# Layer-1 reuse of the low parts of adjacency units through DRAM, with the seven-product scheme widened from seven to nine units per block

A Trainium2 kernel in raw Bass, reviewed for correctness before it was run.

## The reference

~~~python
import numpy as np
import jax
import jax.numpy as jnp
def _softmax(x, axis=-1):
    return jax.nn.softmax(x, axis=axis)
def _gelu(x):
    return jax.nn.gelu(x, approximate=True)
def _silu(x):
    return jax.nn.silu(x)
def _sigmoid(x):
    return jax.nn.sigmoid(x)
def _layernorm(x, axis=-1, eps=1e-05):
    m = jnp.mean(x, axis=axis, keepdims=True)
    v = jnp.var(x, axis=axis, keepdims=True)
    return (x - m) / jnp.sqrt(v + eps)
def _scatter_add(tgt, idx, src, axis=0):
    return tgt.at[idx].add(src)
def _segment_sum(src, seg, n):
    return jax.ops.segment_sum(src, seg, n)
kernel_name = 'mk_adj_resnorm_d2_adj_r2_35a902'
def setup_inputs(seed: int=0):
    np.random.seed(seed)
    _w = jnp.asarray
    def _rec_inputs():
        import jax
        import jax.numpy as jnp
        _gk = jax.random.key(seed)
        x = 7.22e-05 + 1 * jax.random.normal(jax.random.fold_in(_gk, 1), (4096, 256), jnp.float32)
        _w = (1.0 + jnp.arange(4096, dtype=jnp.float32)) ** (-0.5)
        _w = _w / _w.mean()
        _pij = jnp.clip(0.00390625 * _w[:, None] * _w[None, :], 0.0, 1.0)
        _a = jax.random.uniform(jax.random.fold_in(_gk, 2), (4096, 4096)) < _pij
        _a = jnp.logical_or(_a, jnp.eye(4096, dtype=bool))
        _af = _a.astype(jnp.float32)
        _af = _af * jax.random.uniform(jax.random.fold_in(_gk, 3), (4096, 4096), jnp.float32, 0.05, 1)
        adj = _af
        return (x, adj)
    x, adj = _rec_inputs()
    def _L0_gnn_setup():
        import jax, jax.numpy as jnp
        import numpy as np
        N = 8192
        F_IN = 256
        F_OUT = 256
        key = jax.random.key(seed)
        k = jax.random.split(key, 6)
        h = jax.random.normal(k[0], (N, F_IN), dtype=jnp.float32)
        adj = jax.random.uniform(k[1], (N, N), dtype=jnp.float32)
        W_neigh = jax.random.normal(k[2], (F_OUT, F_IN), dtype=jnp.float32) * (1.0 / np.sqrt(F_IN))
        b_neigh = jax.random.normal(k[3], (F_OUT,), dtype=jnp.float32) * 0.01
        W_self = jax.random.normal(k[4], (F_OUT, F_IN), dtype=jnp.float32) * (1.0 / np.sqrt(F_IN))
        b_self = jax.random.normal(k[5], (F_OUT,), dtype=jnp.float32) * 0.01
        return {'h': h, 'adj': adj, 'W_neigh': W_neigh, 'b_neigh': b_neigh, 'W_self': W_self, 'b_self': b_self}
    _L0_gnn_all = _L0_gnn_setup()
    _L0_gnn_in = {k: v for k, v in _L0_gnn_all.items() if k in ('W_neigh', 'b_neigh', 'W_self', 'b_self')}
    del _L0_gnn_all
    def _L1_gnn_setup():
        import jax, jax.numpy as jnp
        import numpy as np
        N = 4096
        DIN = 256
        DOUT = 256
        key = jax.random.key(seed)
        k1, k2, k3 = jax.random.split(key, 3)
        x = jax.random.normal(k1, (N, DIN), dtype=jnp.float32)
        adj = jax.random.uniform(k2, (N, N), dtype=jnp.float32)
        W = jax.random.normal(k3, (DIN, DOUT), dtype=jnp.float32) * (1.0 / np.sqrt(DIN))
        b = jnp.zeros((DOUT,), dtype=jnp.float32)
        return {'x': x, 'adj': adj, 'W': W, 'b': b}
    _L1_gnn_all = _L1_gnn_setup()
    _L1_gnn_in = {k: v for k, v in _L1_gnn_all.items() if k in ('W', 'b')}
    del _L1_gnn_all
    return {'x': x, 'adj': adj, 'L0_gnn_W_neigh': _L0_gnn_in['W_neigh'], 'L0_gnn_b_neigh': _L0_gnn_in['b_neigh'], 'L0_gnn_W_self': _L0_gnn_in['W_self'], 'L0_gnn_b_self': _L0_gnn_in['b_self'], 'L1_gnn_W': _L1_gnn_in['W'], 'L1_gnn_b': _L1_gnn_in['b']}
def reference(x, adj, L0_gnn_W_neigh, L0_gnn_b_neigh, L0_gnn_W_self, L0_gnn_b_self, L1_gnn_W, L1_gnn_b):
    import jax
    import jax.numpy as jnp
    def _L0_gnn_ref(h, adj, W_neigh, b_neigh, W_self, b_self):
        import jax, jax.numpy as jnp
        import numpy as np
        N = 8192
        F_IN = 256
        F_OUT = 256
        deg = jnp.sum(adj, axis=1, keepdims=True) + 1e-05
        adj_norm = adj / deg
        h_neigh = adj_norm @ h
        out = h_neigh @ W_neigh.T + b_neigh + h @ W_self.T + b_self
        return jax.nn.relu(out)
    def _L1_gnn_ref(x, adj, W, b):
        import jax, jax.numpy as jnp
        import numpy as np
        N = 4096
        DIN = 256
        DOUT = 256
        rowsum = adj.sum(axis=1)
        d_inv_sqrt = jnp.where(rowsum > 0, rowsum ** (-0.5), 0.0)
        normalized_adj = d_inv_sqrt[:, None] * adj * d_inv_sqrt[None, :]
        support = normalized_adj @ x
        out = support @ W + b
        return jax.nn.relu(out)
    x = _layernorm(x + _L0_gnn_ref(x, adj, L0_gnn_W_neigh, L0_gnn_b_neigh, L0_gnn_W_self, L0_gnn_b_self), axis=-1)
    x = _layernorm(x + _L1_gnn_ref(x, adj, L1_gnn_W, L1_gnn_b), axis=-1)
    return x
_drawn_inputs = setup_inputs
def setup_inputs(seed=0):
    import zlib
    import numpy as np
    out = dict(_drawn_inputs(seed))
    spreads = {'L1_gnn_b': (0.0, 0.1)}
    factors = {'L0_gnn_b_neigh': 8.0, 'L0_gnn_b_self': 8.0}
    for name, (base, spread) in spreads.items():
        noise = np.random.default_rng([zlib.crc32(name.encode()), seed]).standard_normal(out[name].shape)
        drawn = base * np.exp(spread * noise) if base else spread * noise
        out[name] = jnp.asarray(drawn.astype(out[name].dtype))
    for name, factor in factors.items():
        out[name] = (out[name] * factor).astype(out[name].dtype)
    return out
~~~

## The kernel before

This version passed the check below.

Parts that the change does not touch are left out, as marked.

~~~python
import numpy as np
import concourse.bass as bass
from concourse import mybir
from contextlib import ExitStack
N = 4096
F = 256
P = 128
FH = F // P
JT = N // P
IB = 512
NB = N // IB
TB = IB // P
UJ = 2
NU = JT // UJ
UW = UJ * IB
RING = 4
XC = 4
WHOLE = XC // UJ
ZOWN = JT - TB
HB = IB // 2
HT = TB // 2
TAIL = NU - RING
WARM = 10
SU = (1, 5, 7, 9, 11, 12, 13)
NS = len(SU)
SRING = 3
T_AT = XC + FH
T_UNITS = (4, 6, 9, 11)
S_AT = T_AT + 2 * NS
QP = 32
QS = IB // QP
EPS_DEG = 1e-5
EPS_NORM = 1e-5
TINY = 1e-35
def build(nc, x_nat, xt_in, adj_in, wn_in, bn_in, ws_in, bs_in, w1_in, b1_in, out):
    f32 = mybir.dt.float32
    f32r = mybir.dt.float32r
    bf16 = mybir.dt.bfloat16
    ALU = mybir.AluOpType
    ACT = mybir.ActivationFunctionType
    AX = mybir.AxisListType
    ctx = ExitStack()
    with ctx:
        def sb(name, shape, dt=f32):
            return ctx.enter_context(nc.sbuf_tensor(name, shape, dt))
        def sem(name):
            return ctx.enter_context(nc.semaphore(name))
        x1_dram = nc.dram_tensor("x1_scratch", [NB, TB, P, F], f32, kind="Internal").ap()
        xs = sb("xs", [P, JT, 2, F], f32r)
        zs = sb("zs", [P, ZOWN, 2, F], f32r)
        raw = sb("raw", [P, RING, UW])
        hi = sb("hi", [P, RING, UW], f32r)
        lo = sb("lo", [P, RING, UW], f32r)
        acc = sb("acc", [P, 2, UW])
        st_hi = sb("st_hi", [P, FH, IB], f32r)
        st_lo = sb("st_lo", [P, FH, IB], f32r)
        xt = sb("xt_sb", [P, FH, IB])
        wn = sb("wn_sb", [P, 2, FH, F], f32r)
        ws = sb("ws_sb", [P, 2, FH, F], f32r)
        w1_hi, w1_lo = xs[:, TB:TB + FH, 0, :], xs[:, TB:TB + FH, 1, :]
        res = sb("res", [P, TB, F])
        tt = sb("tt", [P, TB, F])
        bias0 = sb("bias0", [P, F])
        bias1 = sb("bias1", [P, F])
        unit_mat = sb("unit_mat", [P, P + 3 * QP], bf16)
        block_sums = sb("block_sums", [P, 2 * QS])
        sum_parts = sb("sum_parts", [P, 3, QS], bf16)
        row_sums = sb("row_sums", [P, TB])
        ones = sb("ones", [P, 1])
        marks = sb("marks", [P, 3])
        root_in = sb("root_in", [P, 2 * TB])
        root = sb("root", [P, 2 * TB])
        inv_root = sb("inv_root", [P, 2 * TB])
# ... lines 74 to 78 left out
        d_cur = sb("d_cur", [P, TB])
        stats = sb("stats", [P, TB, 6])
        mv = sb("mv", [P, TB, 2])
        sums = sb("sums", [P, TB])
        nmean = sb("nmean", [P, TB])
        squares = sb("squares", [P, TB])
        nmr = sb("nmr", [P, TB])
        eps = sb("eps", [P, 1])
        ps_main = [ctx.enter_context(nc.psum_tensor(f"ps_main{i}", [P, FH, IB], f32)) for i in range(2)]
        ps_epi = ctx.enter_context(nc.psum_tensor("ps_epi", [P, TB, 2 * F], f32))
        raw_full = [sem(f"raw_full{s}") for s in range(RING)]
        x_first_full = sem("x_first_full")
        warm_set = sem("warm_set")
        part_ready, late_ready = sem("part_ready"), sem("late_ready")
        x_full = [sem(f"x_full{s}") for s in range(2)]
        wn_full, ws_full, w1_full, bias_full = sem("wn_full"), sem("ws_full"), sem("w1_full"), sem("bias_full")
        xt_full, res_full = sem("xt_full"), sem("res_full")
        z_joined, t_chain, t_ready = sem("z_joined"), sem("t_chain"), sem("t_ready")
        th_ready, tl_ready = sem("th_ready"), sem("tl_ready")
        s_chain, s_ready = sem("s_chain"), sem("s_ready")
        sh_ready, sl_ready = sem("sh_ready"), sem("sl_ready")
        own_ready = sem("own_ready")
        own_zeroed, u_chain, c_ready = sem("own_zeroed"), sem("u_chain"), sem("c_ready")
        tt_stored = sem("tt_stored")
        ones_set = sem("ones_set")
        xh_ready, xl_ready = sem("xh_ready"), sem("xl_ready")
        wh_ready, wl_ready = sem("wh_ready"), sem("wl_ready")
        xth_ready, xtl_ready = sem("xth_ready"), sem("xtl_ready")
        h_ready, l_ready, acc_done = sem("h_ready"), sem("l_ready"), sem("acc_done")
        bias_summed, unit_set, parts_ready = sem("bias_summed"), sem("unit_set"), sem("parts_ready")
        unit_done = sem("unit_done")
        sth_ready, stl_ready = sem("sth_ready"), sem("stl_ready")
        rs_summed, rs_copied = sem("rs_summed"), sem("rs_copied")
        tile_done, tile_read = sem("tile_done"), sem("tile_read")
        root_ready, root_taken = sem("root_ready"), sem("root_taken")
        mean_ready, squares_ready = sem("mean_ready"), sem("squares_ready")
        norm_ready = sem("norm_ready")
        spread_ready, last_rstd = sem("spread_ready"), sem("last_rstd")
        x1_ready, zh_ready, z_ready = sem("x1_ready"), sem("zh_ready"), sem("z_ready")
        half_done, y_ready = sem("half_done"), sem("y_ready")
        dve_chain = sem("dve_chain")
        block = ctx.enter_context(nc.Block())
        def slot(u):
            return u % RING
        def is_last(e):
            return isinstance(e, int) and e == NB - 1
        def is_first(b):
            return isinstance(b, int) and b == 0
        def xt_unit(b):
            return 11 if is_first(b) else 9
        def x_stage(c):
            if c == 0:
                return acc[:, 1, :].rearrange("p (t f) -> p t f", t=XC)
            return (res, tt)[c % 2][:, :, :]
        def w_stage(i):
            return acc[:, 1, i * IB:(i + 1) * IB].rearrange("p (k f) -> p k f", k=FH)
        def wait_x_split(eng, c):
            eng.wait_ge(xl_ready, c + 1)
        def z_tile(t, e):
            if is_last(e):
                return xs[:, t:t + 1]
            return zs[:, bass.ds(e * TB + t, 1)]
        def late_columns(f):
            return ps_main[0][:, f, 0:HB]
        late_rows = xt[:, FH - 1, HB:IB]
        w1_raw = xt[:, FH - 1, 0:F]
        def by_seven(layer, b):
            return layer == 1 and not isinstance(b, int)
        def tile_sums(layer, e, parity, t):
            if layer == 0 or isinstance(e, int) or t < HT:
                own = 0 if layer == 0 or isinstance(e, int) else parity * HT
                return ps_epi[:, own + t, :]
            return ps_main[parity][:, t - HT, :]
        def own_sums(parity, i):
            return ps_epi[:, parity * HT + i // 2, i % 2 * HB:(i % 2 + 1) * HB]
        own_sbuf = xt
        def s_index(b, u):
            return b * NS + (SU.index(u) - NS)
        def s_sums_of(parity, u):
            return acc[:, (SU.index(u) + 1 - parity) % 2, :]
        def s_sum(parity, u, i):
            return s_sums_of(parity, u)[:, i * HB:(i + 1) * HB]
        def s_part(part, u):
            at = S_AT + SU.index(u) % SRING * 4 + part * 2
            return xs[:, at:at + 2].rearrange("p a c f -> p (a c f)")
        def t_part(part, g, k):
            return xs[:, T_AT + 2 * g + k // 2, part, k % 2 * P:(k % 2 + 1) * P]
        def t_group(j):
            return range(2 * j, min(2 * j + 2, NS))
        def moving_weight(layer, part, k):
            if layer == 0:
                return wn[:, part, k, :]
            return (w1_lo if part else w1_hi)[:, k, :]
        def stationary(layer, part, jt, f):
            if layer == 0:
                return xs[:, jt, part, f * P:(f + 1) * P]
            src = zs[:, jt] if jt < ZOWN else xs[:, jt - ZOWN]
            return src[:, part, f * P:(f + 1) * P]
        def layers(eng, one_block, last_epilogue):
            for layer in range(2):
                one_block(layer, 0, 0, None if layer == 0 else (0, NB - 1))
                with eng.Fori(1, NB - 1, 2) as b:
                    one_block(layer, b, 1, (layer, b - 1))
                    one_block(layer, b + 1, 0, (layer, b))
                one_block(layer, NB - 1, 1, (layer, NB - 2))
            last_epilogue((1, NB - 1))
        @block.sync
        def _(sp):
            def load_x(c):
                if c >= 3:
                    wait_x_split(sp, c - 2)
                sp.dma_start(x_stage(c), x_nat[c]).then_inc(x_full[c % 2], 16)
            def load_weights():
                sp.wait_ge(unit_done, WHOLE)
                wait_x_split(sp, 0)
                sp.dma_start(w_stage(1), ws_in).then_inc(ws_full, 16)
                sp.dma_start(w_stage(0), wn_in).then_inc(wn_full, 16)
            def load_biases():
                for dst, src in ((bias0, bn_in), (bias1, b1_in)):
                    sp.dma_start(dst[:, :], src.rearrange("(a n) -> a n", a=1).to_broadcast([P, F]))\
                      .then_inc(bias_full, 16)
            def load_xt(b, u):
                if u != (9 if is_first(b) else 3):
                    return
                sp.dma_start(xt[:, :, :], xt_in[b]).then_inc(xt_full, 16)
            def load_residual(layer, e, stored=NB):
                if layer == 1:
                    sp.wait_ge(tt_stored, (stored + 1) * 16)
                rows = x_nat[e] if layer == 0 else x1_dram[e].rearrange("t p f -> p t f")
                sp.dma_start(res[:, :, :], rows).then_inc(res_full, 16)
            def one_block(layer, b, parity, epi):
                g0 = b * NU + layer * NB * NU
                for u in range(NU):
                    if epi is None and u == 0:
                        sp.dma_start(raw[:, 0, :], adj_in[0, 0]).then_inc(raw_full[0], 16)
                        continue
                    if not (epi is None and u < RING):
                        if epi is None and u - RING < WHOLE:
                            sp.wait_ge(unit_done, u - RING + 1)
                        else:
                            sp.wait_ge(l_ready, g0 + (u - RING + 1))
                        if layer == 0 or (is_first(b) and u < RING):
                            sp.wait_ge(acc_done, g0 + (u - RING + 1))
                    sp.dma_start(raw[:, slot(u), :], adj_in[b, u]).then_inc(raw_full[slot(u)], 16)
                    if layer == 0:
                        load_xt(b, u)
                    if epi is None:
                        if u % 2 == 1 and 1 < u < NU - 1:
                            load_x((u + 1) // 2)
                        if u == 8:
                            load_weights()
                        if u == 12:
                            load_biases()
                    elif layer == 1 and is_last(b) and u == 8:
                        sp.wait_ge(c_ready, NB - 1)
                        sp.dma_start(w1_raw, w1_in[:, FH - 1, :]).then_inc(w1_full, 16)
                    if layer == 1 and u == NU - 2:
                        load_residual(layer, b, NB - 1 if is_first(b) else NB)
                    elif u == 2 and epi is not None and epi[0] == 0:
                        load_residual(*epi)
                        if layer == 1:
                            sp.dma_start(xt[:, :, 0:F], w1_in).then_inc(w1_full, 16)
            def last_epilogue(epi):
                for t in range(HT):
                    sp.wait_ge(x1_ready, (2 * NB - 1) * TB + t + 1)
                    sp.dma_start(out[NB - 1, t], tt[:, t, :]).then_inc(tt_stored, 16)
                sp.wait_ge(y_ready, 1)
                sp.dma_start(out[NB - 1, HT], tt[:, HT, :]).then_inc(tt_stored, 16)
                sp.wait_ge(tt_stored, (2 * NB + TB) * 16)
            layers(sp, one_block, last_epilogue)
        @block.gpsimd
        def _(pool):
            pool.memset(eps[:, :], EPS_NORM)
            pool.memset(ones[:, :], 1.0).then_inc(ones_set, 1)
            pool.memset(marks[:, 0:1], 0.0).then_inc(tt_stored, 16)
            pool.memset(unit_mat[:, :], 0.0).then_inc(unit_set, 1)
            pool.wait_ge(unit_set, 1)
# ... lines 256 to 265 left out
        def _(act):
            def split_hi(dst, src):
                return act.activation(dst, src, ACT.Copy)
            def prologue(b, v):
                if v == xt_unit(b):
                    act.wait_ge(xt_full, (b + 1) * 16)
                    if not is_first(b):
                        act.wait_ge(tile_done, b * TB)
                    split_hi(st_hi[:, :, :], xt[:, :, :]).then_inc(xth_ready, 1)
            def before_unit(n, parity, v):
                if v == 3:
                    act.wait_ge(unit_done, (n + 1) * NU)
                    split_hi(st_hi[:, :, :], ps_main[parity][:, :, :]).then_inc(sth_ready, 1)
            def joined_columns(e, parity):
                act.wait_ge(c_ready, e + 1)
                split_hi(st_hi[:, :, :], ps_main[parity][:, :, :]).then_inc(sth_ready, 1)
            def take_own(e, parity):
                act.wait_ge(own_zeroed, 1)
                act.wait_ge(unit_done, (e + NB) * NU + (SU[-1] + 1))
                act.activation(own_sbuf[:, :, :], ps_epi[:, parity * HT:(parity + 1) * HT, :], ACT.Copy).then_inc(own_ready, 1)
            def t_hi(j):
                gs = t_group(j)
                rows = slice(T_AT + 2 * gs[0], T_AT + 2 * gs[-1] + 2)
                act.wait_ge(t_ready, j + 1)
                split_hi(xs[:, rows, 0, :], acc[:, 1, 0:len(gs) * IB].rearrange("p (a f) -> p a f", f=F))\
                    .then_inc(th_ready, 1)
            def s_hi(b, parity, u):
# ... lines 293 to 335 left out
            def one_block(layer, b, parity, epi):
                g0 = b * NU + layer * NB * NU
                k0 = b * (NU // RING) + layer * NB * (NU // RING)
                for u in range(NU):
                    if epi is None:
# ... lines 341 to 347 left out
                        if u == 11:
                            act.wait_ge(ws_full, 16)
                            split_hi(ws[:, 0], w_stage(1)).then_inc(wh_ready, 1)
                        if u == 13:
                            act.wait_ge(wn_full, 16)
                            split_hi(wn[:, 0], w_stage(0)).then_inc(wh_ready, 1)
                    else:
                        if epi[0] == 0:
# ... lines 356 to 361 left out
                    if epi is None and u < WHOLE:
                        continue
                    act.wait_ge(raw_full[slot(u)], (k0 + (u // RING + 1)) * 16)
                    if not (epi is None and u < RING):
                        act.wait_ge(unit_done, g0 + (u - RING + 1))
                    by_7 = by_seven(layer, b) and u in SU
                    cols = slice(0, UW - HB if by_7 else UW)
                    split_hi(hi[:, slot(u), cols], raw[:, slot(u), cols]).then_inc(h_ready, 1)
                    if epi is not None and epi[0] == 1 and u == 2:
                        take_own(epi[1], 1 - parity)
# ... lines 372 to 427 left out
            act.wait_ge(ones_set, 1)
            act.activation(marks[:, 1:2], ones[:, :], ACT.Copy).then_inc(h_ready, WHOLE)
            layers(act, one_block, last_epilogue)
        LINKS = (5 + 2 + 2 * TB + 4, 1 + TB + 4)
        @block.vector
        def _(dve):
# ... lines 434 to 437 left out
            def linked(but=0):
                dve.wait_ge(dve_chain, links[1] + links[0] - but)
            def split_lo(dst, src, hi_part):
                return dve.tensor_tensor(dst, src, hi_part.bitcast(f32), ALU.subtract)
            def prologue(b, v, p):
                if (v, p) == (xt_unit(b) + is_first(b), 1):
                    if is_first(b):
                        dve.wait_ge(wh_ready, 1)
                        split_lo(ws[:, 1], w_stage(1), ws[:, 0]).then_inc(wl_ready, 1)
                    dve.wait_ge(xth_ready, b + 1)
                    split_lo(st_lo[:, :, :], xt[:, :, :], st_hi[:, :, :]).then_inc(xtl_ready, 1)
            def begin(layer, e):
                links[0], links[1] = 0, e * LINKS[layer] + (NB * LINKS[0] if layer else 0)
            def sums_to_parts(e, parity, step):
                sums = block_sums[:, 0:QS]
                if step == 0:
                    dve.wait_ge(acc_done, e * NU + NU)
                    link(dve.tensor_reduce(block_sums[:, :], acc[:, parity, :].rearrange("p (c j) -> p c j", j=QP),
                                           AX.X, ALU.add, apply_transpose=True))
# ... lines 457 to 504 left out
            def negate_means(pair):
                linked()
                at = slice(2 * pair, 2 * pair + 2)
                dve.tensor_scalar(nmean[:, at], sums[:, at], -1.0 / F, None, ALU.mult).then_inc(mean_ready, 1)
            def root_argument(n):
                dve.wait_ge(squares_ready, (n + 1) * TB)
# ... lines 511 to 552 left out
            def join_columns(n, e, parity):
                dve.wait_ge(u_chain, e * 4 + 4)
                dve.wait_ge(unit_done, (n + 1) * NU)
                columns = ps_main[parity][:, :, :].rearrange("p f (r i) -> p f r i", i=HB)
                own = own_sbuf[:, :, :].rearrange("p r (f i) -> p f r i", i=HB)
# ... lines 558 to 584 left out
            def s_sums(b, parity, u):
# ... lines 586 to 589 left out
                if SU.index(u) >= 2:
                    dve.wait_ge(sl_ready, g - 1)
                dve.wait_ge(raw_full[slot(u)], (k0 + (u // RING + 1)) * 16)
                dve.tensor_tensor(s3, a11, a21, ALU.subtract).then_inc(s_chain, 1)
                dve.tensor_tensor(s1, a21, a22, ALU.add).then_inc(s_chain, 1)
                dve.wait_ge(s_chain, g * 3 + 1)
                dve.tensor_tensor(s2, a22, s3, ALU.subtract).then_inc(s_chain, 1)
            def s_last_sum(b, parity, u):
                dve.wait_ge(s_chain, s_index(b, u) * 3 + 3)
                dve.tensor_tensor(s_sum(parity, u, 3), raw[:, slot(u), 0:HB], s_sum(parity, u, 1), ALU.subtract)\
                    .then_inc(s_ready, 1)
            def s_lo(b, parity, u):
                dve.wait_ge(sh_ready, s_index(b, u) + 1)
                split_lo(s_part(1, u), s_sums_of(parity, u), s_part(0, u)).then_inc(sl_ready, 1)
            def epilogue(layer, e, parity, v, p):
                n = e + layer * NB
# ... lines 606 to 608 left out
                if (v, p) in ((0, 1), (0, 2), (1, 0), (1, 1)) and layer == 0:
                    sums_to_parts(e, parity, ((0, 1), (0, 2), (1, 0), (1, 1)).index((v, p)))
                if (v, p) in ((2, 1), (2, 2), (3, 0)) and layer == 1:
                    join_own(e, ((2, 1), (2, 2), (3, 0)).index((v, p)))
                if (v, p) == (3, 0) and layer == 1:
                    join_columns(n, e, parity)
                if (v, p) == (3, 1 if layer else 0):
                    dve.wait_ge(sth_ready, n + 1)
                    split_lo(st_lo[:, :, :], ps_main[parity][:, :, :], st_hi[:, :, :]).then_inc(stl_ready, 1)
                if v == 4 and layer == 0:
                    degrees(e, p)
# ... lines 620 to 642 left out
            def one_block(layer, b, parity, epi):
                g0 = b * NU + layer * NB * NU
                def place(u, p):
                    if epi is not None:
                        epilogue(*epi, 1 - parity, u, p)
                    if layer == 0:
                        prologue(b, u, p)
                for u in range(NU):
                    if epi is None:
                        if u % 2 == 0:
                            c = u // 2
                            at = slice(c * XC, (c + 1) * XC)
                            dve.wait_ge(xh_ready, c + 1)
                            split_lo(xs[:, at, 1, :], x_stage(c), xs[:, at, 0, :]).then_inc(xl_ready, 1)
                        if u == 15:
                            dve.wait_ge(bias_summed, 16)
                            dve.wait_ge(bias_full, 32)
                    elif layer == 1 and is_first(b) and u == 6:
                        dve.wait_ge(wh_ready, 3)
                        split_lo(w1_lo, xt[:, :, 0:F], w1_hi).then_inc(wl_ready, 1)
                    place(u, 0)
                    if epi is None and u < WHOLE:
                        dve.wait_ge(raw_full[slot(u)], 16)
                    else:
                        dve.wait_ge(h_ready, g0 + (u + 1))
                        cols = slice(0, UW - HB if by_seven(layer, b) and u in SU else UW)
                        split_lo(lo[:, slot(u), cols], raw[:, slot(u), cols], hi[:, slot(u), cols]).then_inc(l_ready, 1)
                    place(u, 1)
                    if by_seven(layer, b):
                        ahead = [v for v in SU if max(v - 2, 0) == u]
                        slot_taken = u in SU and u + 1 in SU
                        if ahead and not slot_taken:
                            s_sums(b, parity, ahead[0])
                        if u in SU:
                            s_lo(b, parity, u)
                        if ahead and slot_taken:
                            s_sums(b, parity, ahead[0])
                    if layer == 1 and is_first(b):
                        if u in T_UNITS:
                            t_lo(T_UNITS.index(u))
                        if u + 1 in T_UNITS:
                            t_sums(T_UNITS.index(u + 1))
                        if u == NU - 1:
                            dve.memset(ps_epi[:, 0:HT, :], 0.0).then_inc(own_zeroed, 1)
                    if layer == 0:
                        a = acc[:, parity, :]
                        if u == 1:
                            if epi is not None:
                                wait_x_split(dve, 0)
                            dve.tensor_tensor(a, raw[:, slot(0), :], raw[:, slot(1), :], ALU.add)\
                               .then_inc(acc_done, 2)
                        late = 1 if epi is None else 0
                        for v in range(2, NU):
                            if u == min(v + late, NU - 1):
                                dve.wait_ge(acc_done, g0 + v)
                                dve.tensor_tensor(a, a, raw[:, slot(v), :], ALU.add).then_inc(acc_done, 1)
                    place(u, 2)
                    if by_seven(layer, b) and ahead:
                        s_last_sum(b, parity, ahead[0])
                    if epi is None and u == NU - 1:
                        dve.wait_ge(wh_ready, 2)
                        split_lo(wn[:, 1], w_stage(0), wn[:, 0]).then_inc(wl_ready, 1)
                assert epi is None or links[0] == LINKS[epi[0]], links
            def last_epilogue(epi):
# ... lines 707 to 710 left out
                def stationary_lo(f):
                    dve.wait_ge(sth_ready, n + 1 + f)
                    split_lo(st_lo[:, f, 0:HB], ps_main[1][:, f, 0:HB], st_hi[:, f, 0:HB]).then_inc(stl_ready, 1)
                def stationary_lo_late(f):
                    dve.wait_ge(sth_ready, n + 1 + FH + f)
                    split_lo(st_lo[:, f, HB:IB], late_columns(f), st_hi[:, f, HB:IB]).then_inc(stl_ready, 1)
                def statistics(t):
                    linked(but=1 if t % HT == 0 else 0)
                    link(dve.bn_stats(stats[:, t, :], tt[:, t, :]))
                def scaled_rows(t):
# ... lines 721 to 785 left out
            dve.memset(xs[:, JT - 1, :, :].bitcast(f32), 0.0).then_inc(warm_set, 1)
            dve.memset(marks[:, 2:3], 0.0).then_inc(l_ready, WHOLE)
            layers(dve, one_block, last_epilogue)
        @block.tensor
        def _(pe):
# ... lines 791 to 805 left out
            def epilogue(layer, e, parity, u):
# ... lines 807 to 815 left out
                if w in (2, 4):
# ... lines 817 to 822 left out
                    for t in (w - 2, w - 1):
                        product(tile_sums(layer, e, parity, t)[:, 0:F], slice(t * P, (t + 1) * P),
                                lambda part, k: moving_weight(layer, part, k)).then_inc(tile_done, 1)
            def seven_products(b, parity, u, g0):
                g, s = SU.index(u), s_index(b, u)
                first, last_s = u == SU[0], u == SU[-1]
                column = [[ps_main[parity][:, f, r * HB:(r + 1) * HB] for f in range(FH)] for r in range(2)]
                p1, p6, p7, p5 = [own_sums(parity, i) for i in range(4)]
                def b_part(q, f):
                    return lambda part: stationary(1, part, u * UJ + q, f)
                def t_of(k):
                    return lambda part: t_part(part, g, k)
                plain = [(p1, b_part(1, 0), 2), (column[0][0], b_part(0, 0), 0), (column[1][0], t_of(3), 1)]
                summed = [(column[0][1], b_part(0, 1), 3), (p5, t_of(0), 0), (p6, t_of(1), 1), (p7, t_of(2), 2)]
                if first:
                    pe.wait_ge(tl_ready, len(T_UNITS))
                pe.wait_ge(h_ready, g0 + (u + 1))
                for i, part in enumerate((0, 1, 0)):
                    if i == 2:
                        pe.wait_ge(l_ready, g0 + (u + 1))
                    mov = (hi, hi, lo)[i]
                    for ps, st, at in plain:
                        pe.matmul(ps, st(part), mov[:, slot(u), at * HB:(at + 1) * HB],
                                  start=(ps is p1 and first and i == 0), stop=(ps is p1 and last_s and i == 2),
                                  skip_group_check=(ps is p1))
                pe.wait_ge(sh_ready, s + 1)
                for i, part in enumerate((0, 1, 0)):
                    if i == 2:
                        pe.wait_ge(sl_ready, s + 1)
                    mov = s_part((0, 0, 1)[i], u)
                    for n, (ps, st, at) in enumerate(summed):
                        last = pe.matmul(ps, st(part), mov[:, at * HB:(at + 1) * HB],
                                         start=(ps is p5 and first and i == 0), stop=(n > 0 and last_s and i == 2),
                                         skip_group_check=(n > 0))
                last.then_inc(unit_done, 1)
            def one_block(layer, b, parity, epi):
                g0 = b * NU + layer * NB * NU
                ps = ps_main[parity]
                ends = layer == 1 and is_last(b)
                if epi is None:
                    pe.wait_ge(warm_set, 1)
                    for _ in range(WARM):
                        pe.matmul(ps_main[1][:, 0, :], xs[:, JT - 1, 0, 0:P], xs[:, JT - 1, :, :].rearrange("p a f -> p (a f)"),
                                  start=True, stop=True)
                elif layer == 0:
                    wait_x_split(pe, 0)
                if layer == 1 and not is_first(b):
                    pe.wait_ge(squares_ready, b * TB + (NB - 1) * TB)
                for u in range(TAIL if ends else NU):
                    if epi is None and u < WHOLE:
                        for q, f in [(q, f) for q in range(UJ) for f in range(FH)]:
                            if (f, q) == (0, 0):
                                pe.wait_ge(x_first_full, 16)
                                pe.wait_ge(raw_full[slot(u)], 16)
                            jt = u * UJ + q
                            last = pe.matmul(ps[:, f, :], x_stage(0)[:, jt, f * P:(f + 1) * P],
                                             raw[:, slot(u), q * IB:(q + 1) * IB], start=(jt == 0), stop=False)
                        last.then_inc(unit_done, 1)
                        continue
                    if layer == 1 and epi[0] == 0:
                        pe.wait_ge(z_ready, UJ * (u + 1))
                    if layer == 1 and epi[0] == 1 and u == 0:
                        pe.wait_ge(wl_ready, 3)
                    if by_seven(layer, b) and u in SU:
                        seven_products(b, parity, u, g0)
                        epilogue(*epi, 1 - parity, u)
                        continue
                    pe.wait_ge(h_ready, g0 + (u + 1))
                    for i, (part, mov) in enumerate(((0, hi), (1, hi), (0, lo))):
                        if epi is None and u % 2 == 0 and i == 0:
                            pe.wait_ge(xh_ready, u // 2 + 1)
                        if epi is None and u % 2 == 0 and i == 1:
                            wait_x_split(pe, u // 2)
                        if i == 2:
                            pe.wait_ge(l_ready, g0 + (u + 1))
                        for f, q in [(f, q) for f in range(FH) for q in range(UJ)]:
                            jt = u * UJ + q
                            cols = slice(q * IB, (q + 1) * IB)
                            last = pe.matmul(ps[:, f, :], stationary(layer, part, jt, f), mov[:, slot(u), cols],
                                             start=(jt == 0 and i == 0), stop=(jt == JT - 1 and i == 2))
                    last.then_inc(unit_done, 1)
                    if epi is not None:
                        epilogue(*epi, 1 - parity, u)
                    if layer == 0:
                        prologue(b, u)
            def last_epilogue(epi):
                n = 2 * NB - 1
                g0 = n * NU
                def half_unit(h, f, u):
                    if (h, f) == (0, 0):
                        pe.wait_ge(z_ready, UJ * (u + 1))
                        pe.wait_ge(l_ready, g0 + (u + 1))
                    if h == 1 and u == TAIL:
                        pe.wait_ge(part_ready, f + 1)
                    for q in range(UJ):
                        jt = u * UJ + q
                        cols = slice(q * IB + h * HB, q * IB + (h + 1) * HB)
                        for i, (part, mov) in enumerate(((0, hi), (0, lo), (1, hi))):
                            last = pe.matmul(ps_main[1 - h][:, f, 0:HB], stationary(1, part, jt, f),
                                             mov[:, slot(u), cols], start=False, skip_group_check=(h == 1),
                                             stop=(jt == JT - 1 and i == 2))
                    if u == NU - 1:
                        last.then_inc(half_done, 1)
                def half_product(h, k):
                    pe.wait_ge(stl_ready, n + 1 + h * FH + k)
                    for t in range(h * HT, (h + 1) * HT):
                        for q, (st, part) in enumerate(((st_hi, 0), (st_hi, 1), (st_lo, 0))):
                            last = pe.matmul(ps_epi[:, t, 0:F], st[:, k, t * P:(t + 1) * P],
                                             moving_weight(1, part, k),
                                             start=(k == 0 and q == 0), stop=(k == FH - 1 and q == 2))
                        if k == FH - 1:
# ... lines 934 to 940 left out
                for f in range(FH):
                    for u in range(TAIL, NU - 1):
                        half_unit(0, f, u)
                for f in range(FH):
                    half_unit(0, f, NU - 1)
                half_unit(1, 0, TAIL)
                half_unit(1, 0, TAIL + 1)
# ... lines 948 to 950 left out
                half_unit(1, 0, TAIL + 3)
                for u in range(TAIL, NU):
                    half_unit(1, 1, u)
                half_product(1, 0)
                whole_product()
            layers(pe, one_block, last_epilogue)
def kernel(x, adj, L0_gnn_W_neigh, L0_gnn_b_neigh, L0_gnn_W_self, L0_gnn_b_self, L1_gnn_W, L1_gnn_b):
# ... lines 958 to 963 left out
    arrays = {
        "x_nat": np.ascontiguousarray(x.reshape(NB, TB, P, F).transpose(0, 2, 1, 3)),
        "xt": np.ascontiguousarray(x.T.reshape(FH, P, NB, IB).transpose(2, 1, 0, 3)),
        "adj_t": np.ascontiguousarray(adj.T.reshape(NU, UJ, P, NB, IB).transpose(3, 0, 2, 1, 4))
                   .reshape(NB, NU, P, UW),
        "wn": contraction_rows(as_np(L0_gnn_W_neigh).T),
# ... lines 970 to 976 left out
    args = [nc.dram_tensor(name, a.shape, mybir.dt.from_np(a.dtype), kind="ExternalInput").ap()
            for name, a in arrays.items()]
    out = nc.dram_tensor("out", (NB, TB, P, F), mybir.dt.float32, kind="ExternalOutput").ap()
# ... lines 980 to 983 left out
~~~

## The change

Both layers split the same adjacency units into a high and a low f32r part. Five low parts per block (blocks 0 to 6) are now stored to DRAM during layer 0 and loaded back in layer 1, so VectorE skips those subtractions. The time saved on VectorE pays for running nine units per block with seven products instead of eight. The third slot of the sum ring moves into `wn` and `ws`, which layer 0 no longer needs, so that the larger stationary-sum table fits in `xs`.

~~~diff
--- before.py
+++ after.py
@@ -20,13 +20,16 @@
 HB = IB // 2
 HT = TB // 2
 TAIL = NU - RING
 WARM = 10
-SU = (1, 5, 7, 9, 11, 12, 13)
+SU = (1, 2, 5, 6, 7, 9, 10, 12, 13)
 NS = len(SU)
 SRING = 3
+KEPT_FIRST = (4, 6, 8, 10, 11)
+KEPT = (0, 3, 4, 8, 11)
+NK = len(KEPT)
 T_AT = XC + FH
-T_UNITS = (4, 6, 9, 11)
+T_UNITS = (2, 4, 6, 9, 11)
 S_AT = T_AT + 2 * NS
 QP = 32
 QS = IB // QP
 EPS_DEG = 1e-5
@@ -45,8 +48,9 @@
             return ctx.enter_context(nc.sbuf_tensor(name, shape, dt))
         def sem(name):
             return ctx.enter_context(nc.semaphore(name))
         x1_dram = nc.dram_tensor("x1_scratch", [NB, TB, P, F], f32, kind="Internal").ap()
+        lo_dram = nc.dram_tensor("lo_scratch", [NB, NK, P, UW], f32, kind="Internal").ap()
         xs = sb("xs", [P, JT, 2, F], f32r)
         zs = sb("zs", [P, ZOWN, 2, F], f32r)
         raw = sb("raw", [P, RING, UW])
         hi = sb("hi", [P, RING, UW], f32r)
@@ -99,8 +103,10 @@
         sh_ready, sl_ready = sem("sh_ready"), sem("sl_ready")
         own_ready = sem("own_ready")
         own_zeroed, u_chain, c_ready = sem("own_zeroed"), sem("u_chain"), sem("c_ready")
         tt_stored = sem("tt_stored")
+        lo_stored = [sem(f"lo_stored{s}") for s in range(RING)]
+        lo_full = [sem(f"lo_full{s}") for s in range(RING)]
         ones_set = sem("ones_set")
         xh_ready, xl_ready = sem("xh_ready"), sem("xl_ready")
         wh_ready, wl_ready = sem("wh_ready"), sem("wl_ready")
         xth_ready, xtl_ready = sem("xth_ready"), sem("xtl_ready")
@@ -143,8 +149,22 @@
         late_rows = xt[:, FH - 1, HB:IB]
         w1_raw = xt[:, FH - 1, 0:F]
         def by_seven(layer, b):
             return layer == 1 and not isinstance(b, int)
+        def kept(b):
+            if is_first(b):
+                return KEPT_FIRST
+            return () if isinstance(b, int) else KEPT
+        def kept_count(b, u):
+            def same_slot(units):
+                return [v for v in units if slot(v) == slot(u)]
+            at = same_slot(kept(b)).index(u) + 1
+            if is_first(b):
+                return at * 16
+            per_block = len(same_slot(KEPT))
+            return (b * per_block + (len(same_slot(KEPT_FIRST)) - per_block + at)) * 16
+        def lead(v):
+            return v - 1 if v - 1 in SU and v - 2 not in range(1, NU) else max(v - 2, 0)
         def tile_sums(layer, e, parity, t):
             if layer == 0 or isinstance(e, int) or t < HT:
                 own = 0 if layer == 0 or isinstance(e, int) else parity * HT
                 return ps_epi[:, own + t, :]
@@ -158,9 +178,12 @@
             return acc[:, (SU.index(u) + 1 - parity) % 2, :]
         def s_sum(parity, u, i):
             return s_sums_of(parity, u)[:, i * HB:(i + 1) * HB]
         def s_part(part, u):
-            at = S_AT + SU.index(u) % SRING * 4 + part * 2
+            s = SU.index(u) % SRING
+            if s == SRING - 1:
+                return (wn, ws)[part][:, :, :, :].rearrange("p a k f -> p (a k f)")
+            at = S_AT + s * 4 + part * 2
             return xs[:, at:at + 2].rearrange("p a c f -> p (a c f)")
         def t_part(part, g, k):
             return xs[:, T_AT + 2 * g + k // 2, part, k % 2 * P:(k % 2 + 1) * P]
         def t_group(j):
@@ -219,8 +242,19 @@
                             sp.wait_ge(l_ready, g0 + (u - RING + 1))
                         if layer == 0 or (is_first(b) and u < RING):
                             sp.wait_ge(acc_done, g0 + (u - RING + 1))
                     sp.dma_start(raw[:, slot(u), :], adj_in[b, u]).then_inc(raw_full[slot(u)], 16)
+                    if layer == 0 and u - RING in kept(b):
+                        sp.dma_start(lo_dram[b, kept(b).index(u - RING)], lo[:, slot(u), :].bitcast(f32)).then_inc(lo_stored[slot(u)], 16)
+                    if layer == 1 and u - RING + 1 in kept(b):
+                        v = u - RING + 1
+                        if is_first(b) and v == KEPT_FIRST[0]:
+                            for i in range(RING):
+                                stored = sum(slot(w) == i for w in KEPT_FIRST + (NB - 2) * KEPT)
+                                if stored:
+                                    sp.wait_ge(lo_stored[i], stored * 16)
+                        sp.wait_ge(h_ready, g0 + (v + 1))
+                        sp.dma_start(lo[:, slot(v), :].bitcast(f32), lo_dram[b, kept(b).index(v)]).then_inc(lo_full[slot(v)], 16)
                     if layer == 0:
                         load_xt(b, u)
                     if epi is None:
                         if u % 2 == 1 and 1 < u < NU - 1:
@@ -665,13 +699,18 @@
                         dve.wait_ge(raw_full[slot(u)], 16)
                     else:
                         dve.wait_ge(h_ready, g0 + (u + 1))
                         cols = slice(0, UW - HB if by_seven(layer, b) and u in SU else UW)
-                        split_lo(lo[:, slot(u), cols], raw[:, slot(u), cols], hi[:, slot(u), cols]).then_inc(l_ready, 1)
+                        if layer == 0 and u - RING in kept(b):
+                            dve.wait_ge(lo_stored[slot(u)], kept_count(b, u - RING))
+                        if layer == 1 and u in kept(b):
+                            dve.memset(marks[:, 2:3], 0.0).then_inc(l_ready, 1)
+                        else:
+                            split_lo(lo[:, slot(u), cols], raw[:, slot(u), cols], hi[:, slot(u), cols]).then_inc(l_ready, 1)
                     place(u, 1)
                     if by_seven(layer, b):
-                        ahead = [v for v in SU if max(v - 2, 0) == u]
-                        slot_taken = u in SU and u + 1 in SU
+                        ahead = [v for v in SU if lead(v) == u]
+                        slot_taken = ahead and len([v for v in SU if u <= v < ahead[0]]) == 2
                         if ahead and not slot_taken:
                             s_sums(b, parity, ahead[0])
                         if u in SU:
                             s_lo(b, parity, u)
@@ -892,9 +931,11 @@
                         if epi is None and u % 2 == 0 and i == 0:
                             pe.wait_ge(xh_ready, u // 2 + 1)
                         if epi is None and u % 2 == 0 and i == 1:
                             wait_x_split(pe, u // 2)
-                        if i == 2:
+                        if i == 2 and layer == 1 and u in kept(b):
+                            pe.wait_ge(lo_full[slot(u)], kept_count(b, u))
+                        elif i == 2:
                             pe.wait_ge(l_ready, g0 + (u + 1))
                         for f, q in [(f, q) for f in range(FH) for q in range(UJ)]:
                             jt = u * UJ + q
                             cols = slice(q * IB, (q + 1) * IB)
~~~

## The check

The check is the build for the chip, then a run in the instruction-level simulator with its race detector on. The run must end, and the outputs must be finite and agree with the reference within bounds. The ways it can end:

A. it passes
B. a data race: two accesses to the same memory (SBUF, PSUM or DRAM) that nothing orders, a PSUM bank conflict among them
C. a semaphore race: a wait that different increments can meet, or an increment or clear that is not ordered with a wait and can change what the wait sees
D. deadlock or hang: instructions wait on each other for ever, whether the build finds the cycle, the simulator stops, or the run times out
E. NaN or inf turns up in an output or on the way
F. wrong values: finite, but they differ from the reference by more than the check allows
G. a read of memory that was never written or still holds another tile's data, or an access out of bounds
H. the build refuses the kernel: no space, an operand or instruction that the hardware rules do not allow, or a check of the builder such as low-precision accumulation
I. the chip stops the program with an error

## The review, before the run

Constants: NU=16, RING=4, NS=9, T_AT=6, S_AT=24. Each suspicion is traced against the visible code; some ScalarE and VectorE helpers are left out.

**Low parts, layer 0.**
- The store of unit w is issued at u=w+4, after `sp.wait_ge(l_ready, g0 + (u - RING + 1))`, so `lo` is written. The `WHOLE` exception does not reach it, because the first store is at u=8.
- The slot is next written by `split_lo(u)`, behind `lo_stored[slot(u)]`.
- Counts: slot 0 has 2 stores in block 0 and then 3 per block; slot 2 has 2 in all; slot 3 has 1 and then 2 per block. `kept_count` gives (b-1)*3+2+at for slot 0 and (b-1)*2+1+at for slot 3, which is right.
- Only one store per semaphore is in flight: the next store of a slot needs an `l_ready` that follows VectorE's wait.
- In block 0, SyncE reaches u=8, 10, 12, 14 and 15 needing `l_ready`, `acc_done` and `xl_ready` values that VectorE produced earlier, and `unit_done` of the first two units. No cycle.

**Low parts, layer 1.**
- SyncE first waits for totals of 20, 2 and 13 stores (×16). That covers all DRAM read-after-write.
- The load of v is issued at u=v+3 behind `h_ready >= g0+v+1`. ScalarE's split of v waited for `unit_done` of v-4, so PE has finished with that `lo` slot. For v=0 this is unit 12 of the previous block.
- PE waits on `lo_full` with the same cumulative counts. The next writer of the slot follows `unit_done(v)`.
- SyncE's path to the load needs `l_ready(v-1)`. PE formerly needed `l_ready(v)`, so no new cycle arises.
- `raw` reuse: the `marks` memset increments `l_ready` after the `h_ready` wait, so the count stays whole and ScalarE has read `raw`.
- Repeated `marks` writes are on one engine. In the loop, `s_sums` waits on its own chain between any two of them.
- `KEPT` and `SU` are disjoint and layer 0 computes all columns, so each load is a full unit.

**Sum buffers.**
- `lead` maps 1→0, 2→1, 5→3, 6→4, 7→5, 9→7, 10→8, 12→10, 13→11, all distinct and in order.
- `slot_taken` is true only at u=5 (units 5 and 6 pending). There `s_lo(5)` precedes `s_sums(7)`, which needs it through `sl_ready`.
- NS is odd, so the two `acc` halves still alternate across blocks.
- Index 1 skips the `sl_ready` wait. At u=1, `h_ready` implies `unit_done` through unit 13 of the previous block, which consumed the last sum.

**Ring of three.**
- Distances between users of one slot within a block are 5, 4 (units 1, 6, 10), 5, 5 (2, 7, 12) and 4, 4 (5, 9, 13). Across blocks they are 7, 6 and 8.
- The old tuple also had a minimum of 4, so the ScalarE guard still covers it.
- `wn` and `ws` hold 1024 f32r values per partition, exactly one unit. `wn` is last used in layer 1 block 0 and `ws` in layer 0; they are first overwritten in block 1 at unit 5.

**Stationary sums.**
- Nine units need five groups, and `T_UNITS` has five. Rows are 6..23 and the sum ring takes 24..31.
- `t_sums(0)` now runs at u=1 into `acc[:, 1]`. The degree reduce reads that half at (0,1), and three later steps through (1,1) precede the overwrite.
- It reads z of units 1 and 2 (blocks 0 and 1), ready long before. The highest unit, 13, belongs to block 6.
- PE's wait uses `len(T_UNITS)`.

**Build and numerics.** The `bitcast(f32)` avoids a DMA cast, which the Trainium skill's page "DMA: Bandwidth & Descriptors" reserves for the GpSimd queue. The bits remain the already rounded low part. A memset through the same bitcast already feeds an f32r matmul in the passing version. Two more seven-product units add a little rounding.

**Least trusted:** the left-out ScalarE placement of `s_hi` and `t_hi` against the new `SU` and `T_UNITS`, particularly unit 2 with its lead of one. The `by_7` variable points to `s_hi` following the split of its own unit, which is safe.

A 80%, B 6%, C 2%, D 4%, E 1%, F 2%, G 1%, H 4%, I 0%.

Forecast: A.

## The result

The version passed the check. It also gave the right result on a Trainium2 chip.

## An earlier try

An earlier version of this change failed with a semaphore race:

~~~text
SemaphoreRace: SP (I-90) increments semaphore 130:lo_stored from 16 to 32 and is not ordered after DVE (I-2053)'s wait for it >= 16, which can be met by SP (I-76) (incremented it to 16) and also by this update: on hardware the wait may pass after either.
~~~

From that version to this one:

~~~diff
--- before.py
+++ after.py
@@ -98,19 +98,20 @@
         wn_full, ws_full, w1_full, bias_full = sem("wn_full"), sem("ws_full"), sem("w1_full"), sem("bias_full")
         xt_full, res_full = sem("xt_full"), sem("res_full")
         z_joined, t_chain, t_ready = sem("z_joined"), sem("t_chain"), sem("t_ready")
         th_ready, tl_ready = sem("th_ready"), sem("tl_ready")
         s_chain, s_ready = sem("s_chain"), sem("s_ready")
         sh_ready, sl_ready = sem("sh_ready"), sem("sl_ready")
         own_ready = sem("own_ready")
         own_zeroed, u_chain, c_ready = sem("own_zeroed"), sem("u_chain"), sem("c_ready")
         tt_stored = sem("tt_stored")
-        lo_stored, lo_full = sem("lo_stored"), sem("lo_full")
+        lo_stored = [sem(f"lo_stored{s}") for s in range(RING)]
+        lo_full = [sem(f"lo_full{s}") for s in range(RING)]
         ones_set = sem("ones_set")
         xh_ready, xl_ready = sem("xh_ready"), sem("xl_ready")
         wh_ready, wl_ready = sem("wh_ready"), sem("wl_ready")
         xth_ready, xtl_ready = sem("xth_ready"), sem("xtl_ready")
         h_ready, l_ready, acc_done = sem("h_ready"), sem("l_ready"), sem("acc_done")
         bias_summed, unit_set, parts_ready = sem("bias_summed"), sem("unit_set"), sem("parts_ready")
         unit_done = sem("unit_done")
         sth_ready, stl_ready = sem("sth_ready"), sem("stl_ready")
         rs_summed, rs_copied = sem("rs_summed"), sem("rs_copied")
@@ -148,19 +149,25 @@
         late_rows = xt[:, FH - 1, HB:IB]
         w1_raw = xt[:, FH - 1, 0:F]
         def by_seven(layer, b):
             return layer == 1 and not isinstance(b, int)
         def kept(b):
             if is_first(b):
                 return KEPT_FIRST
             return () if isinstance(b, int) else KEPT
         def kept_count(b, u):
-            return (b * NK + (kept(b).index(u) + 1)) * 16
+            def same_slot(units):
+                return [v for v in units if slot(v) == slot(u)]
+            at = same_slot(kept(b)).index(u) + 1
+            if is_first(b):
+                return at * 16
+            per_block = len(same_slot(KEPT))
+            return (b * per_block + (len(same_slot(KEPT_FIRST)) - per_block + at)) * 16
         def lead(v):
             return v - 1 if v - 1 in SU and v - 2 not in range(1, NU) else max(v - 2, 0)
         def tile_sums(layer, e, parity, t):
             if layer == 0 or isinstance(e, int) or t < HT:
                 own = 0 if layer == 0 or isinstance(e, int) else parity * HT
                 return ps_epi[:, own + t, :]
             return ps_main[parity][:, t - HT, :]
         def own_sums(parity, i):
             return ps_epi[:, parity * HT + i // 2, i % 2 * HB:(i % 2 + 1) * HB]
@@ -231,25 +238,28 @@
                     if not (epi is None and u < RING):
                         if epi is None and u - RING < WHOLE:
                             sp.wait_ge(unit_done, u - RING + 1)
                         else:
                             sp.wait_ge(l_ready, g0 + (u - RING + 1))
                         if layer == 0 or (is_first(b) and u < RING):
                             sp.wait_ge(acc_done, g0 + (u - RING + 1))
                     sp.dma_start(raw[:, slot(u), :], adj_in[b, u]).then_inc(raw_full[slot(u)], 16)
                     if layer == 0 and u - RING in kept(b):
-                        sp.dma_start(lo_dram[b, kept(b).index(u - RING)], lo[:, slot(u), :].bitcast(f32)).then_inc(lo_stored, 16)
+                        sp.dma_start(lo_dram[b, kept(b).index(u - RING)], lo[:, slot(u), :].bitcast(f32)).then_inc(lo_stored[slot(u)], 16)
                     if layer == 1 and u - RING + 1 in kept(b):
                         v = u - RING + 1
                         if is_first(b) and v == KEPT_FIRST[0]:
-                            sp.wait_ge(lo_stored, (NB - 1) * NK * 16)
+                            for i in range(RING):
+                                stored = sum(slot(w) == i for w in KEPT_FIRST + (NB - 2) * KEPT)
+                                if stored:
+                                    sp.wait_ge(lo_stored[i], stored * 16)
                         sp.wait_ge(h_ready, g0 + (v + 1))
-                        sp.dma_start(lo[:, slot(v), :].bitcast(f32), lo_dram[b, kept(b).index(v)]).then_inc(lo_full, 16)
+                        sp.dma_start(lo[:, slot(v), :].bitcast(f32), lo_dram[b, kept(b).index(v)]).then_inc(lo_full[slot(v)], 16)
                     if layer == 0:
                         load_xt(b, u)
                     if epi is None:
                         if u % 2 == 1 and 1 < u < NU - 1:
                             load_x((u + 1) // 2)
                         if u == 8:
                             load_weights()
                         if u == 12:
                             load_biases()
@@ -685,19 +695,19 @@
                         dve.wait_ge(wh_ready, 3)
                         split_lo(w1_lo, xt[:, :, 0:F], w1_hi).then_inc(wl_ready, 1)
                     place(u, 0)
                     if epi is None and u < WHOLE:
                         dve.wait_ge(raw_full[slot(u)], 16)
                     else:
                         dve.wait_ge(h_ready, g0 + (u + 1))
                         cols = slice(0, UW - HB if by_seven(layer, b) and u in SU else UW)
                         if layer == 0 and u - RING in kept(b):
-                            dve.wait_ge(lo_stored, kept_count(b, u - RING))
+                            dve.wait_ge(lo_stored[slot(u)], kept_count(b, u - RING))
                         if layer == 1 and u in kept(b):
                             dve.memset(marks[:, 2:3], 0.0).then_inc(l_ready, 1)
                         else:
                             split_lo(lo[:, slot(u), cols], raw[:, slot(u), cols], hi[:, slot(u), cols]).then_inc(l_ready, 1)
                     place(u, 1)
                     if by_seven(layer, b):
                         ahead = [v for v in SU if lead(v) == u]
                         slot_taken = ahead and len([v for v in SU if u <= v < ahead[0]]) == 2
                         if ahead and not slot_taken:
@@ -917,19 +927,19 @@
                         epilogue(*epi, 1 - parity, u)
                         continue
                     pe.wait_ge(h_ready, g0 + (u + 1))
                     for i, (part, mov) in enumerate(((0, hi), (1, hi), (0, lo))):
                         if epi is None and u % 2 == 0 and i == 0:
                             pe.wait_ge(xh_ready, u // 2 + 1)
                         if epi is None and u % 2 == 0 and i == 1:
                             wait_x_split(pe, u // 2)
                         if i == 2 and layer == 1 and u in kept(b):
-                            pe.wait_ge(lo_full, kept_count(b, u))
+                            pe.wait_ge(lo_full[slot(u)], kept_count(b, u))
                         elif i == 2:
                             pe.wait_ge(l_ready, g0 + (u + 1))
                         for f, q in [(f, q) for f in range(FH) for q in range(UJ)]:
                             jt = u * UJ + q
                             cols = slice(q * IB, (q + 1) * IB)
                             last = pe.matmul(ps[:, f, :], stationary(layer, part, jt, f), mov[:, slot(u), cols],
                                              start=(jt == 0 and i == 0), stop=(jt == JT - 1 and i == 2))
                     last.then_inc(unit_done, 1)
                     if epi is not None:
~~~

## Which parts matter

Each of these was run through the same check:

- the change without its part at lines 223 to 223 (from `if layer == 0:`) of the kernel before: deadlocked ("DeadlockException: Deadlock detected! / simulate(): machine quiescent with 42 timeline(s) still parked — deadlock: /   core 0 I-1927: parked on SemWait { wait: SyncWait { sync_type: semaphore, id: 130, ant_name: Some("lo_stored0"), wait_mode: sem_ge_imm, wait_value: Some(16), wait_reg: None }, receive_overhead_ns: 7 }")
- the change without its part at lines 669 to 896 (from `split_lo(lo[:, slot(u), cols], raw[:, slot(u), cols], hi[:, slot(u), c`) of the kernel before: failed with a data race ("RaceCondition: Single-core race (core 0) / WRITE(lo) without proper synchronization with prior op READ(lo) that updates lo_stored0 to 16, but this WRITE only waited on lo_stored0 >= 0. The prior op is SDMA packets on HWDGE queue of SP (qSPDynamicHW) engines 0,1,2,3,4,5,6,7,8,9,10,11,12,13,14,15 (#12 on engine 0). / Prior Instruction I-76 :  SP DMACopy out=[dt.float32@lo_scratch_set:[[1024, 128], [1, 1024]]] in=[dt.float32@lo_set:[[4096, 128], [1, 1024]]] queue=qSPDynamicHW mode=Copy oob_is_err=True cce_op=AluOpType.bypass single_packet=False ant_dge_prec")

## Why

**The store semaphores carry the change.** SyncE issues the store of unit w at its trip u = w+4. VectorE waits before it overwrites that slot: `dve.wait_ge(lo_stored[slot(u)], kept_count(b, u - RING))`.

A wait for one transfer's count is sound only if no later transfer's increments can help to meet it. The next store into slot 0 after unit 4 is that of unit 8, at u=12. SyncE reaches it only behind `sp.wait_ge(l_ready, g0 + (u - RING + 1))`, which needs VectorE's split of unit 8. VectorE issues that split after its wait for 16. So each store on one semaphore is ordered after the wait on the one before.

The earlier try shows the nearby slip. With one `lo_stored`, the second store was that of unit 6, at u=10. The latest work it needs from VectorE is the sum of unit 6 (`acc_done`), which VectorE issues at u=7, before its wait at unit 8. The tool reported exactly this: the increment "from 16 to 32" was "not ordered after" the wait for 16. Four semaphores, with `kept_count` counting per slot, removed it.

By the printed code, a shared `lo_full` looks open to the same fault. The load of unit 6 needs `h_ready` of unit 6, which implies `unit_done` through unit 2, while PE waits for the load of unit 4 later (not run, and the left-out epilogue lines may add waits).

**The wait and the stores are both needed.**
- Without the part at lines 669 to 896, the detector reported a write of `lo` that "only waited on lo_stored0 >= 0", against the store that brings `lo_stored0` to 16. That is the first slot-0 store, unit 4 of block 0.
- Without the part at line 223, the program deadlocked. In code order VectorE's wait for 16 stands at u=8 of layer 0, block 0, before `split_lo`. The missing store stood in SyncE's u=8, after the load into `raw`. Nothing else increments that semaphore, so VectorE parks. No other wait on `lo_stored0` uses the value 16.

**Counts.** Blocks 0 to 6 store 20, 2 and 13 times on slots 0, 2 and 3. SyncE's wait before the first reload uses the same totals. Every kept unit is at most 11, so w+4 stays in the block. Unit 12 would never be stored (not run).

**Reload into `lo`.** The load waits on `h_ready` for v. ScalarE gives that after `unit_done` of v-4, the previous reader of the slot. The `marks` memset keeps `l_ready` counting every unit.

**The sums of unit 2.** `lead(2)` is 1.
- The old rule gives 0 for units 1 and 2 alike. Since only `ahead[0]` is used, the sums of unit 2 would never be made.
- Making them at u=0 would also lose a guarantee. They overwrite the `acc` half of the previous block's unit 13 without an `sl_ready` wait, and by ScalarE's printed wait `h_ready` at u=0 implies `unit_done` through unit 12, not 13. At u=1 it reaches unit 13 (neither slip run).

**Space.** Nine units put `S_AT` at 24, leaving eight rows of `xs`, or two ring slots. The third lies in `wn` and `ws`, 1024 elements per partition each. Three slots in `xs` would end at row 36 of 32 (not run).

**Not settled.** The part at lines 669 to 896 holds several edits, and only its first failure is shown. `SU`, `T_UNITS`, `lead` and the new ring slot were not tried alone. The ScalarE side of the sums is in lines left out, so the pass vouches for it. No timing is shown.

## On a chip

This version also gave the right result on a Trainium2 chip, but one right result does not exercise every DMA timing. The Trainium skill's page "DMA: Bandwidth & Descriptors" says a DMA runs on up to 16 engines that finish independently, so a wait shared by two transfers in flight can pass before the first has landed. The per-slot semaphores rest on that rule, and a race of that kind could stay unseen in any single run.

## The review in hindsight

The forecast was right. The step that decided it was "Only one store per semaphore is in flight: the next store of a slot needs an `l_ready` that follows VectorE's wait." That is the property the earlier version lacked and the reason the semaphore race went away. The slot totals of 20, 2 and 13 also hold.

The review was also right that index 1 may skip the `sl_ready` wait. It gave the reason in numbers: `h_ready` at u=1 reaches unit 13 of the previous block. It did not say how tight this is, since one trip earlier it would reach only unit 12.

One small gap is real. The single-transfer argument was written out for `lo_stored` only, and `lo_full` was checked for its counts. The same argument holds there: the next load into a slot needs `h_ready`, which implies `unit_done` of the unit whose `lo_full` wait PE has already passed. The placement it trusted least, ScalarE's left-out code, caused no failure.

## What to carry to other kernels

When a stream of DMAs signals one counting semaphore, ask whether the next DMA can be issued before the consumer has passed its wait on the current one. If it can, the wait may be met by the wrong transfer; one semaphore per buffer slot removes that fault when reuse of a slot already puts each transfer after the consumer's wait on the one before. When engine work is replaced by a transfer, check both directions of the buffer: the store must finish before the overwrite, and the last reader must finish before the reload. Count every semaphore that the removed work used to increment.
